# A change to a kernel

A Trainium2 kernel in raw Bass. Each change is traced through the code before it is run; then its result is given, and at the end why.

## The inputs

From the reference program:

~~~python
kernel_name = 'mk_adaln_d2_jaxref_r8_7abfa1'
~~~

The reference program's inputs, by name, type and shape:

~~~text
L0_attn_x: float32 [1, 1024, 256]
L0_attn_Wq: float32 [256, 256]
L0_attn_bq: float32 [256]
L0_attn_Wk: float32 [256, 256]
L0_attn_bk: float32 [256]
L0_attn_Wv: float32 [256, 256]
L0_attn_bv: float32 [256]
L0_attn_Wg: float32 [256, 256]
L0_attn_bg: float32 [256]
L0_attn_Wo: float32 [256, 256]
L0_attn_bo: float32 [256]
L0_ffn_gate_W_packed: int32 [2048, 128]
L0_ffn_gate_scales: float32 [2048, 8]
L0_ffn_up_W_packed: int32 [2048, 128]
L0_ffn_up_scales: float32 [2048, 8]
L0_ffn_down_W_packed: int32 [256, 1024]
L0_ffn_down_scales: float32 [256, 64]
L0_c: float32 [1, 256]
L0_wmod: float32 [256, 1536]
L1_attn_Wq: float32 [256, 256]
L1_attn_bq: float32 [256]
L1_attn_Wk: float32 [256, 256]
L1_attn_bk: float32 [256]
L1_attn_Wv: float32 [256, 256]
L1_attn_bv: float32 [256]
L1_attn_Wo: float32 [256, 256]
L1_attn_bo: float32 [256]
L1_ffn_ln1_w: float32 [256]
L1_ffn_ln2_w: float32 [256]
L1_ffn_Wq: float32 [256, 256]
L1_ffn_Wk: float32 [256, 256]
L1_ffn_Wv: float32 [256, 256]
L1_ffn_Wo: float32 [256, 256]
L1_ffn_A: float32 [256, 16]
L1_ffn_B: float32 [16, 1024]
L1_ffn_W_in_base: float32 [1024, 256]
L1_ffn_W_up_base: float32 [1024, 256]
L1_ffn_W_down: float32 [256, 1024]
L1_c: float32 [1, 256]
L1_wmod: float32 [256, 1536]
~~~

## The kernel

This version passes the check below. Parts that the changes do not touch are left out, as marked.

~~~python
from contextlib import ExitStack
import numpy as np
import concourse.bass as bass
from concourse import mybir
ALU = mybir.AluOpType
ACT = mybir.ActivationFunctionType
AX = mybir.AxisListType.X
F32 = mybir.dt.float32
F32R = mybir.dt.float32r
BF16 = mybir.dt.bfloat16
I32 = mybir.dt.int32
U16 = mybir.dt.uint16
P = 128
T = 1024
D = 256
H = 16
DH = D // H
NT = T // P
KC = D // P
HALF = 512
NH = T // HALF
CHUNK = 64
F0, F1 = 2048, 1024
FC = (F0 // P, F1 // P)
FC_BASE = (0, F0 // P)
R = 16
VW = P + 8
PARTS_ROWS = 96
# ... lines 29 to 41 left out
BANKS = p1_banks()
BANKS_END = [max(i for i, x in enumerate(BANKS) if x[0] == blk) + 1 for blk in range(len(BLOCKS))]
STEPS = [(blk, g, c, kt) for blk, (g, c) in enumerate(BLOCKS) for kt in range(4 * c + 4)]
# ... lines 45 to 54 left out
def attention_order():
    hop = 200.0
    order, used = [], 0
# ... lines 58 to 77 left out
        i, half = divmod(scores, 2)
# ... lines 79 to 87 left out
    def ready_value():
        if values == len(STEPS) or (values, 1) not in ex:
            return None
        blk, _, c, kt = STEPS[values]
        return max(ex[(values, 1)] + hop, copied if kt == 0 else 0.0)
    while values < len(STEPS) or maxima or outs:
# ... lines 94 to 108 left out
        t, _, what = min(now, key=lambda x: x[1]) if now else min(choice)
        pe = max(pe, t)
        if what == "max":
            blk, g, c, qt, ch, w, h0, k = BANKS[banks]
# ... lines 113 to 155 left out
def build(nc, a, out):
    ctx = ExitStack()
    with ctx:
        def sb(name, shape, dt=F32):
            return ctx.enter_context(nc.sbuf_tensor(name, shape, dt))
        def sem(name):
            return ctx.enter_context(nc.semaphore(name))
        def overlay(*groups):
            made, most, size = [], 0, {F32: 4, F32R: 4, I32: 4, BF16: 2, U16: 2}
            for group in groups:
                with ExitStack() as e:
                    made.append([e.enter_context(nc.sbuf_tensor(*x)) for x in group])
                most = max(most, sum(int(np.prod(x[1][1:])) * size[x[2]] for x in group))
            sb("hold_" + groups[0][0][0], [P, most // 4], F32)
            return made
# ... lines 171 to 177 stand in the diff
        h_lo = sb("h_lo", [P, KC, T], F32R)
# ... lines 179 to 184 left out
        (wmod0, raw0), (wmod1,), (scale,), (parts, vp), (b_hi, m_hi) = overlay(
            [("wmod0", [P, KC, 1536], F32), ("raw0", [P, 5, KC, D], F32)],
            [("wmod1", [P, KC, 1536], F32)],
            [("scale", [P, 4, 6 * P], F32)],
# ... lines 189 to 203 stand in the diff
                                          [("parts3", [P, 16, HALF], BF16)])
        late = parts3[:, 8:14, :].rearrange("p (a b) t -> p a b t", a=2)
        early = qr[:, 1, 0:6, :].rearrange("p (a b) t -> p a b t", a=2)
        def piece(l, n, half):
            if n < 2:
                return parts[:, n, :, half * HALF:(half + 1) * HALF]
            if half == 0:
                return early[:, n - 2, :, :]
            return late[:, n - 2, :, :] if l else parts2[:, n - 2, :, HALF:T]
        t1 = sb("t1", [P, 2, HALF])
# ... lines 214 to 221 stand in the diff
        vrow = sb("vrow", [7 * KC, P])
        silc = sb("silc", [P, 2, KC])
# ... lines 224 to 237 left out
        spin = sb("spin", [P, HALF], BF16)
# ... lines 239 to 253 left out
        woa = sb("woa", [P, KC, 96])
# ... lines 255 to 275 stand in the diff
            return (S["sp_l"], 2 * l + w + 1) if w < 2 else (S["sp_p"], 6 * l + w - 1)
        block = ctx.enter_context(nc.Block())
        @block.sync
        def _(sp):
            def load(dst, src, s):
                sp.dma_start(dst, src).then_inc(S[s], 16)
            xin = a["L0_attn_x"].rearrange("o (t p) d -> p (o t) d", p=P)
            load(x[:, 0:4, :], xin[:, 0:4, :], "ld_x")
            load(x[:, 4:8, :], xin[:, 4:8, :], "ld_x")
            for i, n in enumerate(["L0_c", "L1_c"]):
# ... lines 286 to 299 stand in the diff
            load(packed[:, 2 * F0:3 * F0].rearrange("p (j h) -> p j h", h=D),
                 a["L0_ffn_down_W_packed"].rearrange("(j p) h -> p j h", p=P), "ld_packed")
# ... lines 302 to 309 stand in the diff
            sp.wait_ge(S["mod_mm"], 2)
            load(wmod1[:, :, :], a["L1_wmod"].rearrange("(c p) n -> p c n", p=P), "ld_wmod1")
            sp.wait_ge(S["wt_hi"], 9)
            sp.wait_ge(S["wt_lo"], 7)
            for i, n in enumerate("qkvo"):
                load(raw[:, i], a[f"L1_ffn_W{n}"].rearrange("(o p) k -> p o k", p=P), "ld_raw2")
            sp.wait_ge(S["mod_mm"], 3)
            for j in range(FC[0] // 2):
                if j >= 4:
                    sp.wait_ge(S["w_sc"], 2 * (j - 4) + 2)
                for m, n in enumerate(["gate", "up"]):
                    load(scale[:, j % 4, m * D:(m + 1) * D],
                         a[f"L0_ffn_{n}_scales"][:, j * D:(j + 1) * D].unsqueeze(1).to_broadcast([8, 16, D]), f"ld_scale{j % 4}")
                load(scale[:, j % 4, 2 * D:3 * D],
                     a["L0_ffn_down_scales"][8 * j:8 * j + 8, :].unsqueeze(1).to_broadcast([8, 16, D]), f"ld_scale{j % 4}")
# ... lines 325 to 341 stand in the diff
                sp.wait_ge(S["m_c"], n + 1)
                sp.dma_start(qr[PARTS_ROWS:PARTS_ROWS + 3, c, 4 * g:4 * g + 4, :].rearrange("p h t -> p (h t)"),
# ... lines 344 to 370 left out
        def _(pe):
# ... lines 372 to 383 left out
            def idle(n, b):
                for _ in range(n):
                    pe.matmul(bank[b][:, :], identb[:, :], spin[:, :], start=True, stop=True)
            def token_major(t, dst, c0, c1, b0=None):
                for kc in range(KC):
# ... lines 389 to 396 stand in the diff
                    half, dt = divmod(u, 2)
# ... lines 398 to 421 left out
            def mlp_in(f, n):
# ... lines 423 to 429 left out
                tok = slice(half * HALF, (half + 1) * HALF)
# ... lines 431 to 576 left out
            def spread_transposes(half):
                pe.wait_ge(S["rp_add"], 8 + 4 * half + 4)
                for w in range(4 * half, 4 * half + 4):
                    dt, is_k = (w // 2) % 2, w % 2
                    if w >= 4:
                        pe.wait_ge(S["sp_r"], w - 3)
                    for j in range(4):
                        c0 = is_k * D + dt * P
                        m = pe.transpose(bank[w % 4][:, j * P:(j + 1) * P], qk[:, 4 * half + j, c0:c0 + P], ident[:, :])
                    m.then_inc(S["qt"], 1)
# ... lines 587 to 589 left out
            for t in range(5, 8):
                project(t)
# ... lines 592 to 597 stand in the diff
                pe.wait_ge(S["const_ok"], 1)
                def bank_free(before):
# ... lines 600 to 604 left out
                    elif what == "rowmax":
                        pe.wait_ge(S["m_c"], len(BLOCKS) * l + i + 1)
# ... lines 607 to 620 stand in the diff
                            h = 4 * g + h0 + j
                            b = bank[at[0]][:, j * w:(j + 1) * w]
                            m = pe.matmul(b, qr[0:PARTS_ROWS, c, h, (qt - 4 * c) * P:(qt - 4 * c + 1) * P],
# ... lines 624 to 634 left out
                    elif what == "score":
                        blk, gp, c, kt = STEPS[i]
                        n = 2 * (len(STEPS) * l + i) + at[0]
                        q0, w = p2_cols(c, kt)
# ... lines 639 to 645 stand in the diff
                            pe.wait_ge(S["ex"], n - 1)
                        for j in range(2):
# ... lines 648 to 704 left out
            for w in range(8):
                half, dt, is_k = w // 4, (w // 2) % 2, w % 2
# ... lines 707 to 709 left out
                tok = slice(half * HALF, (half + 1) * HALF)
                for kc in range(KC):
                    c0 = is_k * D + dt * P
# ... lines 713 to 724 left out
            for half in range(2):
                pe.wait_ge(S["h_ok"], 2 * half + 2)
                tok = slice(half * HALF, (half + 1) * HALF)
# ... lines 728 to 741 left out
        def _(act):
            def weight_hi(i, dst, off):
                if i == 0:
                    act.wait_ge(S["ld_raw0"], 80)
                elif i == 5:
                    act.wait_ge(S["ld_raw1"], 64)
# ... lines 748 to 755 stand in the diff
                act.wait_ge(S["ln_ve"], n + 1)
                act.activation(sd[:, :], ve[:, :], ACT.Sqrt).then_inc(S["ln_sd"], 1)
            def layer_norm_mod(n):
                l, second = divmod(n, 2)
                act.wait_ge(S["mod_ok"], (1, 2, 3, 3)[n])
                for u in range(4):
                    half, dt = divmod(u, 2)
                    act.wait_ge(S["ln_t"], 4 * n + u + 1)
                    act.activation(hT[:, dt, half * HALF:(half + 1) * HALF], bank[u][:, :], ACT.Identity,
                                   scale=onep[:, l, 6 * second + 2 + dt:6 * second + 3 + dt],
                                   bias=mod[:, l, 6 * second + dt:6 * second + dt + 1]).then_inc(S["ln_f"], 1)
            def attention_out(k):
                for u in range(4):
                    half, dt = divmod(u, 2)
                    act.wait_ge(S["att_t"], 4 * k + u + 1)
                    b, dst = bank[(6, 7, 0, 1)[u]], attT[k][:, dt, half * HALF:(half + 1) * HALF]
# ... lines 772 to 776 left out
            def projected(k):
                act.wait_ge(S["mod_ok"], k + 2)
                for u in range(4):
                    half, dt = divmod(u, 2)
                    act.wait_ge(S["wo_m"], 4 * k + u + 1)
                    act.activation(y[:, dt, half * HALF:(half + 1) * HALF], bank[2 + u][:, :], ACT.Identity,
                                   scale=gate[:, k, 4 + dt:5 + dt], bias=gbo[:, k, dt:dt + 1]).then_inc(S["ysem"], 1)
            def v_copy(l, first=0, last=NT):
                for t in range(first, last):
                    act.wait_ge(S["vj"], 8 * (l + 1) + t + 1)
                    if l == 0 and t == 0:
                        act.wait_ge(S["vp_ones"], 1)
                    act.copy(vp[:, t, :, 0:DH], bank[5 + 2 * (t % 2)][:, 0:D].rearrange("p (h d) -> p h d", h=H)
                             ).then_inc(S["vp_e"], 1)
            def split(l, first=0, last=8):
# ... lines 792 to 798 stand in the diff
                        half, n = divmod(w, 4)
# ... lines 800 to 806 stand in the diff
                        middle(w - 1)
            def mlp_operand_hi(u):
                half, dt = divmod(u, 2)
                act.wait_ge(S["h_f"], u + 1)
                act.copy(h_hi[:, dt, half * HALF:(half + 1) * HALF], t2[:, u % 2, :]).then_inc(S["h_hi_s"], 1)
            def attention(l):
                act.activation(sd[:, 0:1], minus1[:, :], ACT.Exp)
                for what, i, *at in ORDER:
                    if what == "score":
                        blk, gp, c, kt = STEPS[i]
# ... lines 817 to 823 stand in the diff
                        b = 4 + 2 * at[0]
# ... lines 825 to 843 left out
            def mlp_weights_hi(f, i):
# ... lines 845 to 847 left out
                if f == 0:
                    act.wait_ge(S["w_sc"], i + 1)
                    src = wd[:, i % 2, :].rearrange("p (m k) -> p m k", k=D)
                else:
                    act.wait_ge(S[f"nat{i}"], 48)
                    src = nat3[:, :, i * D:(i + 1) * D]
                act.copy(wf_hi[:, i % 2, :].rearrange("p (m k) -> p m k", k=D), src).then_inc(S["wf_h"], 2)
            def mlp(f, func):
                units = 2 * FC[f]
                for n in range(units + 1):
                    N = 2 * FC_BASE[f] + n
                    if n < units:
# ... lines 860 to 862 left out
                        act.activation(gl[:, N % 2, :], bank[4][:, :], func, scale=(4.0, 1.0)[f]).then_inc(S["gl_s"], 1)
                        act.wait_ge(S["it_s"], N + 1)
                        if N >= 2:
                            act.wait_ge(S["fdn"], N - 1)
                        act.copy(it_hi[:, N % 2, :], it[:, N % 2, :]).then_inc(S["it_h"], 1)
                    if n % 2 == 0 and n // 2 + 1 < FC[f]:
                        mlp_weights_hi(f, n // 2 + 1)
# ... lines 870 to 877 stand in the diff
            weight_hi(4, woT[0], 0)
            for s in range(NT + 1):
                if s < NT:
                    vg = bank[5 + 2 * (s % 2)]
                    act.wait_ge(S["vj"], s + 1)
                    act.copy(v1[:, s, :, 0:P], vg[:, 0:D].rearrange("p (f k) -> p f k", f=2)).then_inc(S["v_b"], 1)
                    act.copy(g[:, s, :], vg[:, D:2 * D]).then_inc(S["g_b"], 1)
                if s >= 1:
                    act.wait_ge(S["rp_add"], s)
                    act.activation(t2[:, (s - 1) % 2, :], qk[:, s - 1, :], ACT.Exp, bias=minus1[:, :]).then_inc(S["el_ex"], 1)
# ... lines 888 to 949 left out
        def _(ve_):
            dve = ve_
            def weight_lo(i, off):
                dve.wait_ge(S["wt_hi"], i + 1)
                src = raw0[:, i] if i < 5 else raw[:, (i - 5) % 4]
# ... lines 955 to 966 left out
            def layer_norm(n):
# ... lines 968 to 972 left out
                for t in range(NT):
                    dst, src = xn[:, t, :], x[:, t, :]
                    if n == 1:
                        dst, src = dst.rearrange("p (c j) -> p j c", c=KC), src.rearrange("p (j c) -> p j c", c=KC)
                    dve.tensor_scalar(dst, src, mv[:, t, 0:1], rs[:, t:t + 1],
                                      ALU.subtract, ALU.mult).then_inc(S["ln_xn"], 1)
            def halves(n, first=0, last=4):
                for u in range(first, last + 1):
                    if u < last:
                        half, dt = divmod(u, 2)
                        dve.wait_ge(S["ln_f"], 4 * n + u + 1)
                        tok = slice(half * HALF, (half + 1) * HALF)
                        dve.tensor_copy(h_hi[:, dt, tok], hT[:, dt, tok]).then_inc(S["ln_hi"], 1)
                    if u > first:
                        half, dt = divmod(u - 1, 2)
                        dve.wait_ge(S["ln_hi"], 4 * n + u)
                        tok = slice(half * HALF, (half + 1) * HALF)
# ... lines 990 to 998 left out
            def modulation_rest(l):
# ... lines 1000 to 1015 left out
                dve.tensor_tensor(gbo[:, l, :], gate[:, l, 4:6], vec[:, 2 + 2 * l, :], ALU.mult
                                  ).then_inc(S["mod_ok"], 1)
# ... lines 1018 to 1039 stand in the diff
                dve.wait_ge(S["rp_t2"], 8 * l + t + 1)
                dve.scalar_tensor_tensor(qk[:, t, :], t1[:, t % 2, :], 1.0 - l, t2[:, t % 2, :], ALU.add, ALU.add
# ... lines 1042 to 1052 left out
            def split(l, first=0, last=8):
                for w in range(first, last + 1):
# ... lines 1055 to 1069 stand in the diff
                tok = slice(half * HALF, (half + 1) * HALF)
                dve.wait_ge(S["rb_ok"], half + 1)
                if u >= 2:
                    dve.wait_ge(S[ok_sem], ok_base + u - 1)
                dve.scalar_tensor_tensor(t2[:, u % 2, :], hT[:, dt, tok], vec[:, w, dt:dt + 1], rb[:, tok],
                                         ALU.mult, ALU.mult).then_inc(S[f_sem], 1)
            def scaled_low(u, hi_sem, ok_sem):
                half, dt = divmod(u, 2)
                tok = slice(half * HALF, (half + 1) * HALF)
                dve.wait_ge(S[hi_sem], u + 1)
                dve.tensor_tensor(h_lo[:, dt, tok], t2[:, u % 2, :], h_hi[:, dt, tok].bitcast(F32),
                                  ALU.subtract).then_inc(S[ok_sem], 1)
            def low_rank_halves():
                dve.wait_ge(S["a_rep_ok"], 2)
                dve.tensor_copy(a_hi[:, :, :], a_rep[:, :, :]).then_inc(S["ab"], 1)
                dve.wait_ge(S["ab"], 1)
                dve.tensor_tensor(a_lo[:, :, :], a_rep[:, :, :], a_hi[:, :, :].bitcast(F32), ALU.subtract
# ... lines 1087 to 1093 stand in the diff
                                  ).then_inc(S["bst"], 1)
            def mlp_operands(k):
# ... lines 1096 to 1102 left out
            def attention(l):
                for what, i, *at in ORDER:
                    if what == "max":
                        n = len(BANKS) * l + i
                        blk, g, c, qt, ch, w, h0, k = BANKS[i]
# ... lines 1108 to 1111 left out
                        dst = mx[:, nb % 2, h0:h0 + k, qt - 4, ch] if c else m16[:, nb % 2, h0:h0 + k, qt]
# ... lines 1113 to 1164 left out
            def mlp_weights_lo(f, i):
# ... lines 1166 to 1168 left out
                src = wd[:, i % 2, :].rearrange("p (m k) -> p m k", k=D) if f == 0 else nat3[:, :, i * D:(i + 1) * D]
# ... lines 1170 to 1233 left out
            for c in range(16):
# ... lines 1235 to 1239 left out
                dst = cum[:, 0, :, :] if c == 0 else km[:, c % 2, :, :]
# ... lines 1241 to 1304 left out
            for half in range(2):
# ... lines 1306 to 1310 left out
                tok = slice(half * HALF, (half + 1) * HALF)
# ... lines 1312 to 1316 left out
            for u in range(4):
                half, dt = divmod(u, 2)
                dve.wait_ge(S["fdn"], 2 * (FC[0] + FC[1]) - 1 + half)
                tok = slice(half * HALF, (half + 1) * HALF)
                dve.tensor_tensor(hT[:, dt, tok], bank[u][:, :], hT[:, dt, tok], ALU.add).then_inc(S["fs"], 1)
# ... lines 1322 to 1328 stand in the diff
            pool.memset(spin[:, :], 1.0).then_inc(S["spin_ok"], 1)
            pool.memset(tri[:, :], 0.0).then_inc(S["idz"], 1)
            pool.wait_ge(S["idz"], 3)
            pool.affine_select(out=ident[:, :], in_=ident[:, :], compare_op=ALU.not_equal, fill=1.0, base=0,
                               pattern=[[-1, P]], channel_multiplier=1).then_inc(S["ident_ok"], 1)
            pool.wait_ge(S["ident_ok"], 1)
            pool.tensor_scalar(identb[:, :], ident[:, :], 1.0, None, ALU.mult).then_inc(S["ident_ok"], 1)
            blocks = bd[:, 0:P].rearrange("p (h d) -> p h d", d=DH)
            pool.affine_select(out=blocks, in_=blocks, compare_op=ALU.is_ge, fill=0.0, base=0,
                               pattern=[[-DH, 8], [0, DH]], channel_multiplier=1).then_inc(S["idz"], 1)
            pool.affine_select(out=bd[:, P:VW], in_=bd[:, P:VW], compare_op=ALU.is_ge, fill=0.0, base=0,
                               pattern=[[-DH, 8]], channel_multiplier=1).then_inc(S["idz"], 1)
            pool.affine_select(out=tri[:, :], in_=tri[:, :], compare_op=ALU.is_ge, fill=NEG, base=0,
                               pattern=[[-1, P]], channel_multiplier=1).then_inc(S["idz"], 1)
            pool.wait_ge(S["idz"], 6)
            pool.affine_select(out=blocks, in_=blocks, compare_op=ALU.is_ge, fill=0.0, base=DH - 1,
                               pattern=[[DH, 8], [0, DH]], channel_multiplier=-1)
            pool.affine_select(out=bd[:, P:VW], in_=bd[:, P:VW], compare_op=ALU.is_ge, fill=0.0, base=DH - 1,
# ... lines 1347 to 1370 stand in the diff
                q = pool.tensor_scalar(a_rep[:, :, 32 * i:32 * i + R], a_nat[:, :, :], 1.0, None, ALU.mult)
            q.then_inc(S["a_rep_ok"], 1)
            pool.wait_ge(S["sg"], 1)
# ... lines 1374 to 1379 stand in the diff
                    pool.wait_ge(S[f"ld_scale{i // 2 % 4}"], 48 * (i // 8 + 1))
                    if i >= 2:
                        pool.wait_ge(S["wf_l"], 2 * (i - 1))
# ... lines 1383 to 1390 left out
                if f == 0:
# ... lines 1392 to 1396 left out
                    pool.memset(vp[:, :, :, :], 1.0).then_inc(S["vp_ones"], 1)
                for n in range(2 * FC[f]):
                    N = 2 * FC_BASE[f] + n
                    pool.wait_ge(S["it_h"], N + 1)
                    if N >= 2:
                        pool.wait_ge(S["fdn"], N - 1)
                    pool.tensor_tensor(it_lo[:, N % 2, :], it[:, N % 2, :], it_hi[:, N % 2, :].bitcast(F32),
# ... lines 1404 to 1419 stand in the diff
                    n = len(BLOCKS) * l + blk
                    b = n % 2
                    if c:
                        pool.wait_ge(S["m_max"], len(FULL) * l + FULL.index(blk) + 1)
# ... lines 1424 to 1428 left out
                    pool.tensor_scalar(m3[:, b, 0, :, :], m, 1.0, None, ALU.mult).then_inc(S["m_step"], 1)
                    pool.wait_ge(S["m_step"], 4 * n + 1)
                    pool.tensor_tensor(mr[:, :, :], m, m3[:, b, 0, :, :], ALU.subtract).then_inc(S["m_step"], 1)
                    pool.wait_ge(S["m_step"], 4 * n + 2)
                    pool.tensor_scalar(m3[:, b, 1, :, :], mr[:, :, :], 1.0, None, ALU.mult).then_inc(S["m_step"], 1)
                    pool.wait_ge(S["m_step"], 4 * n + 3)
                    pool.tensor_tensor(m3[:, b, 2, :, :], mr[:, :, :], m3[:, b, 1, :, :], ALU.subtract
                                       ).then_inc(S["m_step"], 1)
            low_parts(0)
            attention(0)
            low_parts(1)
            attention(1)
            mlp(1)
def rope_tables():
    f = np.float32
# ... lines 1444 to 1453 left out
_INS = ["L0_attn_x", "L0_attn_Wq", "L0_attn_Wk", "L0_attn_Wv", "L0_attn_Wg",
# ... lines 1455 to 1459 left out
_TRANSPOSED = [f"L0_attn_W{n}" for n in "qkvgo"] + [f"L1_attn_W{n}" for n in "qkvo"]
_TRANSPOSED += [f"L1_ffn_W{n}" for n in "qkv"] + ["L1_ffn_W_down", "L0_ffn_down_W_packed", "L0_ffn_down_scales"]
def kernel(**inputs):
# ... lines 1463 to 1469 left out
    given = {n: _np.ascontiguousarray(inputs[n].T if n in _TRANSPOSED else inputs[n]) for n in _INS}
# ... lines 1471 to 1474 left out
    mods = _np.array(inputs["L0_wmod"]).reshape(D, 6, P, KC)
    given["L0_wmod"] = _np.ascontiguousarray(_np.concatenate(
        [mods[:, :3].reshape(D, 3 * D), mods[:, 3:5].transpose(0, 1, 3, 2).reshape(D, 2 * D), mods[:, 5].reshape(D, D)], 1))
# ... lines 1478 to 1485 stand in the diff
    out = nc.dram_tensor("out_0", (1, T, D), _mybir.dt.float32, kind="ExternalOutput").ap()
# ... lines 1487 to 1489 left out
~~~

## The check

Each version is built for the chip and then run in the instruction-level simulator with its race detector on. The run must end, and the outputs must be finite and agree with the reference within bounds. A version can fail by a data race, a semaphore race, a deadlock, NaN or inf, wrong values, a read of memory that it has not written, or a refusal by the build. The simulator fills memory that was never written with NaN and refuses most reads of bytes that still belong to an earlier tile.

## Change 1, to the kernel above

~~~diff
--- before.py
+++ after.py
@@ -171,7 +171,7 @@
         x = sb("x", [P, NT, D])
         xn = sb("xn", [P, NT, D])
         y = xn[:, :, :].rearrange("p a b -> p (a b)").rearrange("p (c t) -> p c t", c=KC)
-        rest = xn[:, 0:4, :].rearrange("p a b -> p (a b)").rearrange("p (c t) -> p c t", c=2)
+        rest = xn[:, :, :].rearrange("p a b -> p (a b)").rearrange("p (c t) -> p c t", c=4)
         att = xn
         hT = sb("hT", [P, KC, T])
         h_hi = sb("h_hi", [P, KC, T], F32R)
@@ -189,15 +189,16 @@
             [("parts", [P, 2, 3, T], BF16), ("vp", [P, NT, H, 32], F32)],
             [("b_hi", [P, F1], F32R), ("m_hi", [P, T], F32R)])
         raw = sb("raw", [P, 4, KC, D])
-        ((packed, wf_hi, wf_lo, wd, nib, sgn, dbl, r16, gl, it, it_hi, it_lo), (_, v1, g, qT, cum, km), (nat,),
+        ((wf_hi, wf_lo, gl, it, it_hi, it_lo, packed, wd, nib, sgn, dbl, r16), (v1, g, qT, km, _, _, cum), (_, nat),
          (qr, kr)) = overlay(
-            [("packed", [P, 3 * F0], I32), ("wf_hi", [P, 2, 6 * P], F32R), ("wf_lo", [P, 2, 6 * P], F32R),
-             ("wd", [P, 2, 6 * P], F32), ("nib", [P, 6 * P], U16), ("sgn", [P, 6 * P], U16),
-             ("dbl", [P, 6 * P], BF16), ("r16", [P, 4 * P], U16), ("gl", [P, 2, HALF], F32),
-             ("it", [P, 2, HALF], F32), ("it_hi", [P, 2, HALF], F32R), ("it_lo", [P, 2, HALF], F32R)],
-            [("packed_", [P, 3 * F0], I32), ("v1", [P, NT, 2, VW], F32), ("g", [P, NT, D], F32),
-             ("qT", [P, KC, T], F32), ("cum", [P, 4, 2, VW], F32), ("km", [P, 2, 2, VW], F32)],
-            [("nat", [P, 3 * F0], F32)],
+            [("wf_hi", [P, 2, 6 * P], F32R), ("wf_lo", [P, 2, 6 * P], F32R), ("gl", [P, 2, HALF], F32),
+             ("it", [P, 2, HALF], F32), ("it_hi", [P, 2, HALF], F32R), ("it_lo", [P, 2, HALF], F32R),
+             ("packed", [P, 3 * F0], I32), ("wd", [P, 2, 6 * P], F32), ("nib", [P, 6 * P], U16),
+             ("sgn", [P, 6 * P], U16), ("dbl", [P, 6 * P], BF16), ("r16", [P, 4 * P], U16)],
+            [("v1", [P, NT, 2, VW], F32), ("g", [P, NT, D], F32), ("qT", [P, KC, T], F32),
+             ("km", [P, 2, 2, VW], F32), ("gap", [P, 7168 - 2 * NT * VW - NT * D - KC * T - 4 * VW], F32),
+             ("packed_", [P, 3 * F0], I32), ("cum", [P, 4, 2, VW], F32)],
+            [("gap2", [P, 7168], F32), ("nat", [P, 3 * F0], F32)],
             [("qr", [P, NH, H, HALF], BF16), ("kr", [P, NH, H, HALF], BF16)])
         nat3 = nat[:, :].rearrange("p (m x) -> p m x", m=3)
         (qk,), (pt,), (parts3,) = overlay([("qk", [P, NT, 2 * D], F32)], [("pt", [P, 4, 2, HALF], F32)],
@@ -214,8 +215,9 @@
         t2 = sb("t2", [P, 2, HALF])
         osb = t1
         rb = sb("rb", [P, T])
-        bias = sb("bias", [P, 6 * D], BF16)
-        sel = sb("sel", [P, P], BF16)
+        brow = sb("brow", [12, P])
+        bpart = sb("bpart", [12, 3, P], BF16)
+        bias = sb("bias", [3, 6 * D], BF16)
         rope_c = sb("rope_c", [P, 2, NT, DH])
         rope_s = sb("rope_s", [P, 2, NT, DH])
         vec = sb("vec", [P, 7, KC])
@@ -255,21 +257,22 @@
         b_raw = sb("b_raw", [P, F1])
         psum = ctx.enter_context(nc.psum_tensor("psum", [P, 8, HALF], F32))
         bank = [psum[:, i, :] for i in range(8)]
-        scr = nc.dram_tensor("parts_scratch", [4, P, 3, T], BF16, kind="Internal").ap()
+        scr = nc.dram_tensor("parts_scratch", [4, NH, 3, P, HALF], BF16, kind="Internal").ap()
         names = """ld_x ld_vec ld_wmod0 ld_wmod0b ld_raw0 ld_bias ld_rope ld_packed ld_wmod1
             ld_raw1 ld_raw2 ld_a ld_b
-            idz sel_ok bias_z bias_s bias_ok ident_ok spin_ok const_ok vp_ones kr_ones a_rep_ok b_zero
+            idz bias_s bias_ok ident_ok spin_ok const_ok vp_ones kr_ones a_rep_ok b_zero
             silu_c mod_mm mod_cp mod_1 mod_2 mod_ok vec_t vec_ok nib_ok
             wt_hi wt_lo
             ln_stats ln_mv ln_ve ln_sd ln_rs ln_xn ln_t ln_f ln_hi ln_hl
             pj vj v_b g_b rp_t1 rp_t2 rp_add el_ex el_f sg
             q_t q_e kv kmd cu oc cd cr ca att_w
             att_t at_e wo_m ysem bt x_upd
-            qt sp_h sp_r sp_m sp_l sp_p pw0 pw1 pw2 pw3 qr_ld0 qr_ld1 qr_ld2 qr_ld3 vp_e
+            qt sp_h sp_r sp_m sp_l sp_p qr_ld0 qr_ld1 qr_ld2 qr_ld3 vp_e
             p1_s p1_mx m_max m_step m_t m_c m_ld0 m_ld1 s2 ex pv ob ot at_r
             u_t ss_ok ss_ve ss_sd ss_rs dg rb_m rb_ok a_f a_hi_s woa_m woa_ok ab
             z_m z_ok ha_m mm_f mm_h mm_ok bst h_f h_hi_s h_ok fs
             dq w_sc wf_h wf_l g_m u_m gl_s it_s it_h it_l fdn out_done""".split()
+        names += [f"{z}w{i}" for z in "qk" for i in range(4)]
         names += [f"nat{i}" for i in range(FC[1])] + [f"ld_scale{i}" for i in range(4)]
         S = {n: sem(n) for n in names}
         def low_part(l, w):
@@ -286,14 +289,16 @@
                 load(vrow[2 * i:2 * i + 2, :], a[n].rearrange("o (c p) -> (o c) p", p=P), "ld_vec")
             for i, n in enumerate(["L0_attn_bo", "L1_attn_bv", "L1_attn_bo", "L1_ffn_ln1_w", "L1_ffn_ln2_w"]):
                 load(vrow[4 + 2 * i:6 + 2 * i, :], a[n].rearrange("(c p) -> c p", p=P), "ld_vec")
+            load(brow[:, :], a["bias_rows"].rearrange("(c p) -> c p", p=P), "ld_bias")
             wm0 = a["L0_wmod"].rearrange("(c p) n -> p c n", p=P)
             load(wmod0[:, :, 0:512], wm0[:, :, 0:512], "ld_wmod0")
             for i, n in enumerate("qkvgo"):
                 load(raw0[:, i], a[f"L0_attn_W{n}"].rearrange("(o p) k -> p o k", p=P), "ld_raw0")
-            sp.wait_ge(S["bias_z"], 1)
-            load(rb[0:P:32, 0:4 * D], a["bias_rows"][0:4 * D].partition_broadcast(4), "ld_bias")
             load(rope_c[:, :, :, :], a["rope_cos"].rearrange("p (l t d) -> p l t d", l=2, t=NT), "ld_rope")
             load(rope_s[:, :, :, :], a["rope_sin"].rearrange("p (l t d) -> p l t d", l=2, t=NT), "ld_rope")
+            sp.wait_ge(S["bias_s"], 4)
+            for i in range(3):
+                load(bias[i:i + 1, :], bpart[:, i, :], "bias_ok")
             load(wmod0[:, :, 512:1536], wm0[:, :, 512:1536], "ld_wmod0b")
             load(packed[:, 0:F0], a["L0_ffn_gate_W_packed"], "ld_packed")
             load(packed[:, F0:2 * F0], a["L0_ffn_up_W_packed"], "ld_packed")
@@ -302,8 +307,6 @@
             for i, n in enumerate("qkvo"):
                 load(raw[:, i], a[f"L1_attn_W{n}"].rearrange("(o p) k -> p o k", p=P), "ld_raw1")
             load(a_nat[:, :, :], a["L1_ffn_A"].rearrange("(o p) r -> p o r", p=P), "ld_a")
-            sp.wait_ge(S["bias_ok"], 1)
-            load(rb[0:P:32, 0:2 * D], a["bias_rows"][4 * D:6 * D].partition_broadcast(4), "ld_bias")
             sp.wait_ge(S["b_zero"], 1)
             for i in range(3):
                 load(b_raw[32 * i:32 * i + R, :], a["L1_ffn_B"], "ld_b")
@@ -325,17 +328,19 @@
             def parts_out(l, half, dt):
                 for is_k in range(2):
                     w2 = 2 * dt + is_k
-                    tok = slice(half * HALF, (half + 1) * HALF)
                     sp.wait_ge(*low_part(l, 4 * half + w2))
-                    sp.dma_start(scr[w2, :, :, tok], piece(l, w2, half)).then_inc(S[f"pw{2 * half + dt}"], 16)
+                    sp.dma_start(scr[w2, half].rearrange("s p t -> p s t"), piece(l, w2, half)).then_inc(S[f"{'qk'[is_k]}w{2 * half + dt}"], 16)
             def spread(l, half, dt):
-                tok = slice(half * HALF, (half + 1) * HALF)
-                sp.wait_ge(S[f"pw{2 * half + dt}"], 32 * (l + 1))
-                for is_k, (dst, order) in enumerate([(qr, (0, 1, 0, 1, 0, 2)), (kr, (1, 1, 2, 2, 0, 1))]):
-                    for slot, part in enumerate(order):
-                        sp.dma_start(dst[slot:PARTS_ROWS:6, half, 8 * dt:8 * dt + 8, :],
-                                     scr[2 * dt + is_k, :, part, tok].rearrange("(h d) t -> d h t", d=DH)
-                                     ).then_inc(S[f"qr_ld{2 * half + dt}"], 16)
+                for is_k, dst in enumerate((qr, kr)):
+                    sp.wait_ge(S[f"{'qk'[is_k]}w{2 * half + dt}"], 16 * (l + 1))
+                    for part, (first, n) in enumerate(((0, 3), (3, 2), (5, 1))):
+                        src = scr[2 * dt + is_k, half].rearrange("s (d h) t -> s d (h t)", d=DH)
+                        if is_k:
+                            src = src[0:n]
+                        else:
+                            src = src[part:part + 1].to_broadcast([n, DH, 8 * HALF])
+                        sp.dma_start(dst[DH * first:DH * (first + n), half, 8 * dt:8 * dt + 8, :].rearrange("r h t -> r (h t)"),
+                                     src).then_inc(S[f"qr_ld{2 * half + dt}"], 16)
             def row_max(l, blk):
                 n = len(BLOCKS) * l + blk
                 g, c = BLOCKS[blk]
@@ -389,8 +394,10 @@
                     m = mm3(dst, h_hi[:, kc, t * P:(t + 1) * P], h_lo[:, kc, t * P:(t + 1) * P],
                             w_hi[:, kc, c0:c1], w_lo[:, kc, c0:c1], kc == 0, kc == KC - 1 and b0 is None)
                 if b0 is not None:
-                    pe.wait_ge(S["bias_ok"], 1 + b0 // T)
-                    m = pe.matmul(dst, sel[:, :], bias[:, b0:b0 + c1 - c0], start=False, stop=True)
+                    if b0 == 0 and t == 0:
+                        pe.wait_ge(S["spin_ok"], 1)
+                        pe.wait_ge(S["bias_ok"], 48)
+                    m = pe.matmul(dst, spin[0:3, 0:P], bias[:, b0:b0 + c1 - c0], start=False, stop=True)
                 return m
             def attention_transposes(k):
                 for u in range(4):
@@ -592,6 +599,7 @@
             pe.wait_ge(S["ln_f"], 12)
             idle(8, 0)
             spread_transposes(1)
+            idle(9, 4)
             def attention(l):
                 pe.wait_ge(S["sp_r"], 8 * l + 8)
                 pe.wait_ge(S["vp_e"], 8 * l + 8)
@@ -607,14 +615,14 @@
                     else:
                         pe.wait_ge(S["att_w"], 8 * (l + 1) + i + 1)
                 if l == 0:
-                    idle(4, 3)
+                    idle(8, 3)
                 loaded = []
                 for what, i, *at in ORDER:
                     if what == "max":
                         blk, g, c, qt, ch, w, h0, k = BANKS[i]
                         if (g // 2, c) not in loaded:
                             loaded.append((g // 2, c))
-                            pe.wait_ge(S[f"qr_ld{2 * c + g // 2}"], 16 * 12 * (l + 1))
+                            pe.wait_ge(S[f"qr_ld{2 * c + g // 2}"], 16 * 6 * (l + 1))
                         bank_free(at[1])
                         diag = ch == qt // 4
                         for j in range(k):
@@ -639,7 +647,7 @@
                         if kt == 0 and at[0] == 0:
                             if blk == 0:
                                 idle(6, 4)
-                                pe.wait_ge(S["kr_ones"], 1)
+                                pe.wait_ge(S["kr_ones"], 4)
                             nb = len(BLOCKS) * l + blk
                             pe.wait_ge(S[f"m_ld{nb % 2}"], 16 * (nb // 2 + 1))
                         if i >= 1:
@@ -748,8 +756,8 @@
                     act.wait_ge(S["vj"], 8)
                 elif i == 9:
                     act.wait_ge(S["ld_raw2"], 64)
-                    act.wait_ge(S["pw1"], 32)
-                    act.wait_ge(S["pw3"], 32)
+                    act.wait_ge(S["qw3"], 16)
+                    act.wait_ge(S["kw3"], 16)
                 src = raw0[:, i] if i < 5 else raw[:, (i - 5) % 4]
                 act.copy(dst[:, :, off:off + D], src).then_inc(S["wt_hi"], 1)
             def layer_norm_std(n):
@@ -792,7 +800,7 @@
                 def middle(w):
                     act.wait_ge(S["sp_r"], 8 * l + w + 1)
                     half, n = divmod(w, 4)
-                    act.copy(piece(l, n, half)[:, (1, 2)[n % 2], :], rest[:, w % 2, :]
+                    act.copy(piece(l, n, half)[:, (1, 2)[n % 2], :], rest[:, w % 4, :]
                              ).then_inc(S["sp_m"], 1)
                 for w in range(first, last + 1):
                     if w < last:
@@ -800,7 +808,8 @@
                         act.wait_ge(S["qt"], 8 * l + w + 1)
                         if l == 1 and w == 0:
                             for i in range(4):
-                                act.wait_ge(S[f"pw{i}"], 32)
+                                act.wait_ge(S[f"qw{i}"], 16)
+                                act.wait_ge(S[f"kw{i}"], 16)
                         act.copy(piece(l, n, half)[:, (0, 1)[n % 2], :], bank[w % 4][:, :]
                                  ).then_inc(S["sp_h"], 1)
                     if w > first:
@@ -817,7 +826,8 @@
                         n = 2 * (len(STEPS) * l + i) + at[0]
                         w = p2_cols(c, kt)[1]
                         if l == 1 and i == 1 and at[0] == 0:
-                            act.wait_ge(S["pw3"], 64)
+                            act.wait_ge(S["qw3"], 32)
+                            act.wait_ge(S["kw3"], 32)
                         act.wait_ge(S["s2"], n + 1)
                         if n >= 4:
                             act.wait_ge(S["pv"], n - 3)
@@ -870,8 +880,8 @@
             act.wait_ge(S["vec_t"], 1)
             act.copy(vec[:, :, :], bank[4][:, 0:7 * KC].rearrange("p (i c) -> p i c", c=KC)).then_inc(S["vec_ok"], 1)
             act.wait_ge(S["vec_ok"], 1)
+            act.activation(silc[:, :, :], vec[:, 0:2, :], ACT.Silu).then_inc(S["silu_c"], 1)
             layer_norm_std(0)
-            act.activation(silc[:, :, :], vec[:, 0:2, :], ACT.Silu).then_inc(S["silu_c"], 1)
             for i in range(4):
                 weight_hi(i, w_hi, i * D)
             layer_norm_mod(0)
@@ -1018,22 +1028,29 @@
             def pairs(ap, l, i):
                 if l == 0:
                     return ap.rearrange("p (h j two) -> p h j two", h=2 * H, two=2)[:, :, :, i]
-                return ap.rearrange("p (h two j) -> p h two j", h=2 * H, two=2)[:, :, i, :]
+                return ap.rearrange("p (g two j h) -> p g two j h", g=4, two=2, h=8)[:, :, i, :, :]
             def rope_cos(l, t):
                 dve.wait_ge(S["pj"], 8 * l + t + 1)
                 if t >= 2:
                     dve.wait_ge(S["rp_add"], 8 * l + t - 1)
-                dve.tensor_tensor(t1[:, t % 2, :].rearrange("p (h d) -> p h d", d=DH),
-                                  bank[4 + 2 * (t % 2)][:, :].rearrange("p (h d) -> p h d", d=DH),
-                                  rope_c[:, l, t, :].unsqueeze(1).to_broadcast([P, 2 * H, DH]), ALU.mult
-                                  ).then_inc(S["rp_t1"], 1)
+                if l == 0:
+                    z = [v.rearrange("p (h d) -> p h d", d=DH) for v in (t1[:, t % 2, :], bank[4 + 2 * (t % 2)][:, :])]
+                    c = rope_c[:, l, t, :].unsqueeze(1).to_broadcast([P, 2 * H, DH])
+                else:
+                    z = [v.rearrange("p (g d h) -> p g d h", g=4, h=8) for v in (t1[:, t % 2, :], bank[4 + 2 * (t % 2)][:, :])]
+                    c = rope_c[:, l, t, :].unsqueeze(1).unsqueeze(3).to_broadcast([P, 4, DH, 8])
+                dve.tensor_tensor(z[0], z[1], c, ALU.mult).then_inc(S["rp_t1"], 1)
             def rope_sin(l, t):
                 if l == 0 and t >= 2:
                     dve.wait_ge(S["el_f"], t - 1)
                 for i in range(2):
                     z = pairs(t2[:, t % 2, :], l, i), pairs(bank[4 + 2 * (t % 2)][:, :], l, 1 - i)
                     s = rope_s[:, l, t, :].rearrange("p (j two) -> p two j" if l == 0 else "p (two j) -> p two j", two=2)[:, i, :]
-                    q = dve.tensor_tensor(z[0], z[1], s.unsqueeze(1).to_broadcast([P, 2 * H, DH // 2]), ALU.mult)
+                    if l == 0:
+                        s = s.unsqueeze(1).to_broadcast([P, 2 * H, DH // 2])
+                    else:
+                        s = s.unsqueeze(1).unsqueeze(3).to_broadcast([P, 4, DH // 2, 8])
+                    q = dve.tensor_tensor(z[0], z[1], s, ALU.mult)
                 q.then_inc(S["rp_t2"], 1)
             def rope_add(l, t):
                 dve.wait_ge(S["rp_t1"], 8 * l + t + 1)
@@ -1055,15 +1072,15 @@
                     if w < last:
                         half, n = divmod(w, 4)
                         dve.wait_ge(S["sp_h"], 8 * l + w + 1)
-                        if w >= 2:
-                            dve.wait_ge(*low_part(l, w - 2))
-                        dve.tensor_tensor(rest[:, w % 2, :], bank[w % 4][:, :],
+                        if w >= 4:
+                            dve.wait_ge(*low_part(l, w - 4))
+                        dve.tensor_tensor(rest[:, w % 4, :], bank[w % 4][:, :],
                                           piece(l, n, half)[:, (0, 1)[n % 2], :], ALU.subtract
                                           ).then_inc(S["sp_r"], 1)
                     if first < w <= 2:
                         half, n = divmod(w - 1, 4)
                         dve.wait_ge(S["sp_m"], 8 * l + w)
-                        dve.tensor_tensor(piece(l, n, half)[:, (2, 0)[n % 2], :], rest[:, (w - 1) % 2, :],
+                        dve.tensor_tensor(piece(l, n, half)[:, (2, 0)[n % 2], :], rest[:, (w - 1) % 4, :],
                                           piece(l, n, half)[:, (1, 2)[n % 2], :], ALU.subtract).then_inc(S["sp_l"], 1)
             def scaled_product(u, w, f_sem, ok_sem, ok_base):
                 half, dt = divmod(u, 2)
@@ -1087,7 +1104,8 @@
                                   ).then_inc(S["ab"], 1)
                 dve.wait_ge(S["ld_b"], 48)
                 for i in range(4):
-                    dve.wait_ge(S[f"pw{i}"], 64)
+                    dve.wait_ge(S[f"qw{i}"], 32)
+                    dve.wait_ge(S[f"kw{i}"], 32)
                 dve.tensor_copy(b_hi[0:96, :], b_raw[0:96, :]).then_inc(S["bst"], 1)
                 dve.wait_ge(S["bst"], 1)
                 dve.tensor_tensor(b_hi[32:64, :], b_raw[32:64, :], b_hi[32:64, :].bitcast(F32), ALU.subtract
@@ -1322,7 +1340,6 @@
             update(3)
         @block.gpsimd
         def _(pool):
-            pool.memset(rb[:, :], 0.0).then_inc(S["bias_z"], 1)
             pool.memset(ident[:, :], 0.0).then_inc(S["idz"], 1)
             pool.memset(bd[:, :], 1.0).then_inc(S["idz"], 1)
             pool.memset(minus1[:, :], -1.0)
@@ -1347,24 +1364,15 @@
                                pattern=[[DH, 8]], channel_multiplier=-1).then_inc(S["const_ok"], 1)
             pool.memset(b_raw[0:96, :], 0.0).then_inc(S["b_zero"], 1)
             pool.memset(a_rep[:, :, :], 0.0).then_inc(S["a_rep_ok"], 1)
-            pool.memset(sel[:, :], 0.0).then_inc(S["sel_ok"], 1)
-            for i, row in enumerate((0, 64, 96)):
-                pool.wait_ge(S["sel_ok"], i + 1)
-                pool.memset(sel[row:row + 1, :], 1.0).then_inc(S["sel_ok"], 1)
-            pool.wait_ge(S["sel_ok"], 4)
-            def bias_parts(i, n):
-                dst, src = bias[:, i * T:i * T + n], rb[:, 0:n]
-                pool.wait_ge(S["ld_bias"], 16 * (i + 1))
-                pool.tensor_scalar(dst, src, 1.0, None, ALU.mult).then_inc(S["bias_s"], 1)
-                pool.wait_ge(S["bias_s"], 3 * i + 1)
-                pool.tensor_tensor(src[64:P], src[64:P], dst[64:P], ALU.subtract).then_inc(S["bias_s"], 1)
-                pool.wait_ge(S["bias_s"], 3 * i + 2)
-                pool.tensor_scalar(dst[64:P], src[64:P], 1.0, None, ALU.mult).then_inc(S["bias_s"], 1)
-                pool.wait_ge(S["bias_s"], 3 * i + 3)
-                pool.tensor_tensor(dst[96:P], src[96:P], dst[96:P], ALU.subtract).then_inc(S["bias_ok"], 1)
-            bias_parts(0, 4 * D)
-            bias_parts(1, 2 * D)
-            pool.wait_ge(S["bias_ok"], 2)
+            pool.wait_ge(S["ld_bias"], 16)
+            pool.tensor_scalar(bpart[:, 0, :], brow[:, :], 1.0, None, ALU.mult).then_inc(S["bias_s"], 1)
+            pool.wait_ge(S["bias_s"], 1)
+            pool.tensor_tensor(brow[:, :], brow[:, :], bpart[:, 0, :], ALU.subtract).then_inc(S["bias_s"], 1)
+            pool.wait_ge(S["bias_s"], 2)
+            pool.tensor_scalar(bpart[:, 1, :], brow[:, :], 1.0, None, ALU.mult).then_inc(S["bias_s"], 1)
+            pool.wait_ge(S["bias_s"], 3)
+            pool.tensor_tensor(bpart[:, 2, :], brow[:, :], bpart[:, 1, :], ALU.subtract).then_inc(S["bias_s"], 1)
+            pool.wait_ge(S["bias_s"], 4)
             pool.wait_ge(S["ld_a"], 16)
             pool.wait_ge(S["a_rep_ok"], 1)
             for i in range(3):
@@ -1374,6 +1382,13 @@
             for t in range(NT):
                 pool.wait_ge(S["ca"], t + 1)
                 pool.tensor_tensor(att[:, t, :], att[:, t, :], g[:, t, :], ALU.mult).then_inc(S["att_w"], 1)
+            def minus_ones(i):
+                if i == 0:
+                    pool.wait_ge(S["wf_l"], 2 * FC[0])
+                pool.wait_ge(S["it_l"], 2 * FC[0] - 3 + i)
+                pool.memset(kr[PARTS_ROWS:PARTS_ROWS + 3, i // 2, 8 * (i % 2):8 * (i % 2) + 8, :].bitcast(F32),
+                            float(np.array([0xBF80BF80], np.uint32).view(np.float32)[0])).then_inc(S["kr_ones"], 1)
+                pool.wait_ge(S["kr_ones"], i + 1)
             def mlp(f):
                 def scaled(i):
                     pool.wait_ge(S["nib_ok"], i + 1)
@@ -1404,16 +1419,14 @@
                                        ALU.subtract).then_inc(S["it_l"], 1)
                     if n % 2 == 1 and f == 0 and n // 2 + 2 < FC[f]:
                         scaled(n // 2 + 2)
+                    if f == 0 and n >= 2 * FC[f] - 4:
+                        minus_ones(n - 2 * FC[f] + 4)
             mlp(0)
-            pool.wait_ge(S["fdn"], 2 * FC[0])
-            pool.memset(kr[PARTS_ROWS:PARTS_ROWS + 3, :, :, :].bitcast(F32),
-                        float(np.array([0xBF80BF80], np.uint32).view(np.float32)[0])).then_inc(S["kr_ones"], 1)
-            pool.wait_ge(S["kr_ones"], 1)
             def low_parts(l):
                 for w in range(2, 8):
                     half, n = divmod(w, 4)
                     pool.wait_ge(S["sp_m"], 8 * l + w + 1)
-                    pool.tensor_tensor(piece(l, n, half)[:, (2, 0)[n % 2], :], rest[:, w % 2, :],
+                    pool.tensor_tensor(piece(l, n, half)[:, (2, 0)[n % 2], :], rest[:, w % 4, :],
                                        piece(l, n, half)[:, (1, 2)[n % 2], :], ALU.subtract).then_inc(S["sp_p"], 1)
             def attention(l):
                 for blk, (g, c) in enumerate(BLOCKS):
@@ -1478,8 +1491,12 @@
     for n in ("L1_ffn_W_in_base", "L1_ffn_W_up_base"):
         given[n] = _np.ascontiguousarray(
             inputs[n].reshape(FC[1], P, KC, P).transpose(0, 3, 2, 1).reshape(F1, D))
-    given["bias_rows"] = _np.concatenate([_np.array(inputs[n]) for n in (
-        "L0_attn_bq", "L0_attn_bk", "L0_attn_bv", "L0_attn_bg", "L1_attn_bq", "L1_attn_bk")])
+    spread = _np.arange(D).reshape(2, 8, DH).transpose(0, 2, 1).reshape(-1)
+    for n in ("L1_attn_Wq", "L1_attn_Wk", "L1_ffn_Wq", "L1_ffn_Wk"):
+        given[n] = _np.ascontiguousarray(given[n][:, spread])
+    given["bias_rows"] = _np.concatenate(
+        [_np.array(inputs[n]) for n in ("L0_attn_bq", "L0_attn_bk", "L0_attn_bv", "L0_attn_bg")]
+        + [_np.array(inputs[n])[spread] for n in ("L1_attn_bq", "L1_attn_bk")])
     for name, arr in [*given.items(), ("rope_cos", cos), ("rope_sin", sin)]:
         arrays[f"in_{name}"] = arr
         args[name] = nc.dram_tensor(f"in_{name}", arr.shape, _mybir.dt.from_np(arr.dtype), kind="ExternalInput").ap()
~~~

### Trace

1. The diff in order.
- `rest` becomes 4 slots of 512 words over all of `xn`.
- The big overlay is reordered, and `nat` moves behind `gap2`.
- `bias` becomes [3, 1536]. `brow` and `bpart` are new, and `sel` goes.
- `scr` becomes [4, NH, 3, P, HALF]. `pw*` becomes `qw*`/`kw*`, and `bias_z` and `sel_ok` go.
- SP: `brow` load, three `bpart`→`bias` DMAs on `bias_ok`, a new `parts_out`, and `spread` with 6 DMAs.
- PE: K=3 bias matmul on `spin`, `idle(9, 4)`, `idle(8, 3)`, waits 16*6 and `kr_ones` 4.
- ACT: `qw`/`kw` waits, `rest` modulo 4, Silu moved earlier.
- DVE: layer-1 rope in (g, d, h) order, with `rest` waits at w-4.
- Pool: `rb` memset removed, bias parts, `minus_ones`.
- Host: Wq, Wk and bias columns permuted by `spread`.

2. Overlay arithmetic, in words.
- Group A: wf_hi 0–1536, wf_lo –3072, gl –4096, it –5120, it_hi –6144, it_lo –7168, packed –13312, wd –14848, nib/sgn/dbl/r16 –16256.
- Group B: v1 0–2176, g –4224, qT –6272, km –6816, gap 352 –7168, packed_ –13312, cum –14400.
- `nat` is 7168–13312, qr 0–8192, kr 8192–16384.

`packed_` lies exactly on `packed`, so the early load touches nothing live. The maximum stays 16384, so space barely grows. The unpack counts are 12, 7, 2 and 2, and they match.

3. Can MLP 0 overwrite linear-attention data? `wd` now lies on `cum`. Pool's printed order puts all eight `ca` waits and `att_w` products before `mlp(0)`. `ca` 8 follows the final outputs, which consumed cum, v1 and qT. `wf_hi` waits `w_sc`, which comes behind that, and `it` and `gl` follow the weights. The small dequant buffers start at 14848, past cum's 14400. These overlaps are ordered.

4. `minus_ones` runs at n=28..31 and writes kr rows 96–98 in 2048-word pieces from 8192. Live there are packed and wd. `pool.wait_ge(S["wf_l"], 2 * FC[0])` asks for 32, which is all 16 low weights, so wd has been read by DVE and, through `wf_h`, by ACT. Can it hang? At n=28 Pool has already issued `it_l` 29 and, at n=27, `scaled(15)`. The low weights of i=15 need weights 13 released, hence `fdn` through n=27, which needs `it_l` 28. Progress is possible. The waits 29..32 are Pool's own counts. it, gl and wf stay below 7168, clear of kr. PE's `kr_ones` 4 matches four increments.

5. `nat` now overlaps qr's tail and kr 8192–13312, where it formerly overlapped qr 0–6144. The waits before those loads are left out, so whether they cover the last kr reads cannot be shown. This remains a residual risk.

6. Bias path. `brow` is 12×128 = 1536 values. The Pool chain is `bias_s` 1, 2, 3, 4, with a wait between dependents. SP waits 4, and three DMAs raise `bias_ok` to 48. The shapes [1,1536] and [12,128] differ, but the printed scale load already pairs [128,256] with [8,16,256], so equal counts should do here too. Nothing Pool waits for before this comes from a later SP load. The stationary operand `spin[0:3, 0:P]` is ones, K=3, at partition 0, so it sums three parts. PE waits only when b0 is 0 and t is 0. Whether that call precedes the v/g call is left out. The `rb` memset served the old bias staging.

7. `rest`, slot w%4, 4×512 = 2048 words. w=4 reuses slot 0 after `low_part(l, 0)`, and w=7 reuses slot 3 after `low_part(l, 3)`. Slots 2 and 3 now cover tiles 4–7 of xn. For l=0, could the split overwrite them before PE transposes them? If, as the visible `range(5, 8)` implies, tiles 0–4 are projected earlier, project(4) needs half 1 normalised, so its transposes are complete. At the far end, Pool runs `low_parts(0)` before any `attention` m step that PE's outputs need, so `att` writes come later.

8. The `rest` question for l=1: the PE order of layer norm 3's transposes is left out. The Trainium skill's TensorE page says matmuls complete in program order, so transposes issued ahead of the projections close it.

9. `idle(9, 4)` writes bank 4, whose last readers are the rope operations on even t. `spread_transposes(1)` waited for `rp_add` 16, after both rope reads. Later bank-4 writes are PE's own. `idle(8, 3)` follows the `sp_r` 8 wait. Both banks are free.

10. Waits on parts. `weight_hi(9)` drops the old pw1 wait. `piece` with half 0 and n≥2 uses `early` in qr, while half 1 uses `parts2`, so qw3 and kw3 cover `parts2`. `low_rank_halves` waits 32 on all eight. Each `qw`/`kw` gets one DMA of 16 per layer, and `qr_ld` gets 2×3 DMAs, so 96(l+1) is exact.

11. Layout. `spread` maps [dt][d][h] ← [dt][h][d]. `(d h) t -> d (h t)` then gives 8×512 = 4096 contiguous elements per d. For rope, g=4, two=2, j=8, h=8 is 512, and d = 8·two + j is as before. The broadcasts have three free dims, within the three 3-D patterns of the Trainium skill's DVE scalar-operands page. Both attention layers' Wq and Wk are permuted, and so are the two biases that exist here. The orders agree.

12. Do the six part products survive? q is stored hi, mid, low. For k, `(0, 1)[n % 2]`, `(1, 2)[n % 2]` and `(2, 0)[n % 2]` store low, hi, mid. Formerly the pairs were hi·hi, mid·hi, hi·mid, mid·mid, hi·low, low·hi. Now q hi meets k rows 0,1,2: hi·low, hi·hi, hi·mid. q mid meets `src[0:2]`: mid·low and mid·hi. q low meets `src[0:1]`: low·low. So mid·mid and low·hi are lost and two negligible products take their place.

13. Size of that loss: a bf16 part leaves a remainder of at most about 2^-8, so mid·mid and low·hi are each at most about 2^-16 of a product. The three largest products remain, and the score error is near 3e-5 relative or less. Row maxima use the same rows and stay consistent. Only very large logits or a very tight bound would turn this into a failure.

14. Weighing: no ordering fault follows from the printed lines. The riskiest new access is the kr memset during MLP 0, closed by the `wf_l` 32 wait. The certain defect is the k-part pairing, but its effect is small. The hidden `nat` waits and the bias call order stay open. A pass is more likely than wrong values.

Verdict before the run: it passes the check (chance of passing: 62 in 100).

### Result

The version passed the check. It also gave the right result on a Trainium2 chip.

## Why change 1 passed

A near version was refused by the build:

~~~text
AssertionError: Cannot rearrange SBTensorHandle or PSumTensorHandle across different partitions
  line 1495, in kernel: build(nc, args, out)
  line 280, in build: @block.sync
  line 354, in _: spread(l, 0, 0)
  line 344, in spread: sp.dma_start(dst[DH * first:DH * (first + n), half, 8 * dt:8 * dt + 8, :].rearrange(
~~~

From that version to this one (the hunks that bear on the fault; 5 others are left out):

~~~diff
--- before.py
+++ after.py
@@ -257,5 +258,5 @@
         psum = ctx.enter_context(nc.psum_tensor("psum", [P, 8, HALF], F32))
         bank = [psum[:, i, :] for i in range(8)]
-        scr = nc.dram_tensor("parts_scratch", [4, P, 3, T], BF16, kind="Internal").ap()
+        scr = nc.dram_tensor("parts_scratch", [4, NH, 3, P, HALF], BF16, kind="Internal").ap()
         names = """ld_x ld_vec ld_wmod0 ld_wmod0b ld_raw0 ld_bias ld_rope ld_packed ld_wmod1
             ld_raw1 ld_raw2 ld_a ld_b
@@ -328,20 +329,17 @@
                 for is_k in range(2):
                     w2 = 2 * dt + is_k
-                    tok = slice(half * HALF, (half + 1) * HALF)
                     sp.wait_ge(*low_part(l, 4 * half + w2))
-                    sp.dma_start(scr[w2, :, :, tok], piece(l, w2, half)).then_inc(S[f"{'qk'[is_k]}w{2 * half + dt}"], 16)
+                    sp.dma_start(scr[w2, half].rearrange("s p t -> p s t"), piece(l, w2, half)).then_inc(S[f"{'qk'[is_k]}w{2 * half + dt}"], 16)
             def spread(l, half, dt):
-                tok = slice(half * HALF, (half + 1) * HALF)
                 for is_k, dst in enumerate((qr, kr)):
                     sp.wait_ge(S[f"{'qk'[is_k]}w{2 * half + dt}"], 16 * (l + 1))
-                    for first, n in ((0, 3), (3, 2), (5, 1)):
-                        src = scr[2 * dt + is_k].rearrange("(h d) s t -> s d h t", d=DH)[:, :, :, tok]
+                    for part, (first, n) in enumerate(((0, 3), (3, 2), (5, 1))):
+                        src = scr[2 * dt + is_k, half].rearrange("s (d h) t -> s d (h t)", d=DH)
                         if is_k:
                             src = src[0:n]
                         else:
-                            p0 = (0, 3, 5).index(first)
-                            src = src[p0:p0 + 1].to_broadcast([n, DH, 8, HALF])
-                        sp.dma_start(dst[DH * first:DH * (first + n), half, 8 * dt:8 * dt + 8, :].rearrange(
-                            "(s d) h t -> s d h t", d=DH), src).then_inc(S[f"qr_ld{2 * half + dt}"], 16)
+                            src = src[part:part + 1].to_broadcast([n, DH, 8 * HALF])
+                        sp.dma_start(dst[DH * first:DH * (first + n), half, 8 * dt:8 * dt + 8, :].rearrange("r h t -> r (h t)"),
+                                     src).then_inc(S[f"qr_ld{2 * half + dt}"], 16)
             def row_max(l, blk):
                 n = len(BLOCKS) * l + blk
@@ -1033,13 +1029,16 @@
                 if l == 0:
                     return ap.rearrange("p (h j two) -> p h j two", h=2 * H, two=2)[:, :, :, i]
-                return ap.rearrange("p (h two j) -> p h two j", h=2 * H, two=2)[:, :, i, :]
+                return ap.rearrange("p (g two j h) -> p g two j h", g=4, two=2, h=8)[:, :, i, :, :]
             def rope_cos(l, t):
                 dve.wait_ge(S["pj"], 8 * l + t + 1)
                 if t >= 2:
                     dve.wait_ge(S["rp_add"], 8 * l + t - 1)
-                dve.tensor_tensor(t1[:, t % 2, :].rearrange("p (h d) -> p h d", d=DH),
-                                  bank[4 + 2 * (t % 2)][:, :].rearrange("p (h d) -> p h d", d=DH),
-                                  rope_c[:, l, t, :].unsqueeze(1).to_broadcast([P, 2 * H, DH]), ALU.mult
-                                  ).then_inc(S["rp_t1"], 1)
+                if l == 0:
+                    z = [v.rearrange("p (h d) -> p h d", d=DH) for v in (t1[:, t % 2, :], bank[4 + 2 * (t % 2)][:, :])]
+                    c = rope_c[:, l, t, :].unsqueeze(1).to_broadcast([P, 2 * H, DH])
+                else:
+                    z = [v.rearrange("p (g d h) -> p g d h", g=4, h=8) for v in (t1[:, t % 2, :], bank[4 + 2 * (t % 2)][:, :])]
+                    c = rope_c[:, l, t, :].unsqueeze(1).unsqueeze(3).to_broadcast([P, 4, DH, 8])
+                dve.tensor_tensor(z[0], z[1], c, ALU.mult).then_inc(S["rp_t1"], 1)
             def rope_sin(l, t):
                 if l == 0 and t >= 2:
@@ -1048,5 +1047,9 @@
                     z = pairs(t2[:, t % 2, :], l, i), pairs(bank[4 + 2 * (t % 2)][:, :], l, 1 - i)
                     s = rope_s[:, l, t, :].rearrange("p (j two) -> p two j" if l == 0 else "p (two j) -> p two j", two=2)[:, i, :]
-                    q = dve.tensor_tensor(z[0], z[1], s.unsqueeze(1).to_broadcast([P, 2 * H, DH // 2]), ALU.mult)
+                    if l == 0:
+                        s = s.unsqueeze(1).to_broadcast([P, 2 * H, DH // 2])
+                    else:
+                        s = s.unsqueeze(1).unsqueeze(3).to_broadcast([P, 4, DH // 2, 8])
+                    q = dve.tensor_tensor(z[0], z[1], s, ALU.mult)
                 q.then_inc(S["rp_t2"], 1)
             def rope_add(l, t):
@@ -1487,6 +1492,10 @@
         given[n] = _np.ascontiguousarray(
             inputs[n].reshape(FC[1], P, KC, P).transpose(0, 3, 2, 1).reshape(F1, D))
-    given["bias_rows"] = _np.concatenate([_np.array(inputs[n]) for n in (
-        "L0_attn_bq", "L0_attn_bk", "L0_attn_bv", "L0_attn_bg", "L1_attn_bq", "L1_attn_bk")])
+    spread = _np.arange(D).reshape(2, 8, DH).transpose(0, 2, 1).reshape(-1)
+    for n in ("L1_attn_Wq", "L1_attn_Wk", "L1_ffn_Wq", "L1_ffn_Wk"):
+        given[n] = _np.ascontiguousarray(given[n][:, spread])
+    given["bias_rows"] = _np.concatenate(
+        [_np.array(inputs[n]) for n in ("L0_attn_bq", "L0_attn_bk", "L0_attn_bv", "L0_attn_bg")]
+        + [_np.array(inputs[n])[spread] for n in ("L1_attn_bq", "L1_attn_bk")])
     for name, arr in [*given.items(), ("rope_cos", cos), ("rope_sin", sin)]:
         arrays[f"in_{name}"] = arr
~~~

The easiest place to break is the destination of `spread`. The near version wrote `dst[DH * first:DH * (first + n), ...].rearrange("(s d) h t -> s d h t", d=DH)`, which splits the partition dim of an SBUF tensor. The build refused it: "Cannot rearrange SBTensorHandle or PSumTensorHandle across different partitions". That message states the deciding rule. The Trainium skill's DMA page (DMA: Bandwidth & Descriptors) gives a matching hardware limit: on the SBUF side of a DMA the partition is taken from dim 0 only.

This version keeps rows whole with `.rearrange("r h t -> r (h t)")`. The split into s and d is left to the DRAM side alone: `scr[2 * dt + is_k, half].rearrange("s (d h) t -> s d (h t)", d=DH)`. For that, d must be the outer index within each 128 rows. The host columns `arange(D).reshape(2, 8, DH).transpose(0, 2, 1)` supply it for both Wq/Wk pairs and the two biases, and the layer-1 rope reads in the same order, `g=4, two=2, j=8, h=8`. Each d run is 8 × 512 = 4096 elements, contiguous because `scr` now keeps `P, HALF` innermost per part. With n of 3, 2 and 1, rows 0–47, 48–79 and 80–95 fill the 96 rows, and six DMAs give the 96 that PE awaits per layer.

The near version was refused at the build, so it never ran, and what its five left-out hunks would have done is not known.

The trace in hindsight. The forecast was right. Step 11 decided it: source order, host columns and rope agree. It did not ask whether the SBUF destination's `rearrange` is legal, the point on which the near version was refused.

Step 4 is incomplete where it says "Live there are packed and wd": nib, sgn, dbl and r16 at words 14848–16256 also lie under kr, in the last piece, 14336–16384. Its `wf_l` wait of 32 still covers them.

Step 12 recounts correctly: mid·mid and low·hi give way to mid·low and low·low. The pass shows that loss stays within bounds on these inputs.

Steps 5, 6, 7 and 8 rested partly on left-out lines, as did step 4's slot release. The race detector reported nothing for `nat` over kr, the bias call order or the `rest` slots.

To carry over. When a spread DMA is regrouped, check that the SBUF side keeps its partition dim whole, and that any reordering moved to the DRAM side is matched by the host weights, biases and rope that feed it.
